# Gated cross-attention, then a two-expert routed feed-forward layer with normalisation

A Trainium2 kernel in raw Bass, and a series of changes to it. Each change is traced through the code, then its result is given.

The first part runs 32 pairs of batch rows through a software pipeline in which `skewed` gives each engine its own lags, so that one iteration holds stages of several pairs. PE does the transposes, scores, gate and routing matmuls into named PSUM banks, ACT copies them out and evaluates Exp and Tanh, the vector engine reduces and combines, and Pool and SP add, load and store. The second part sorts the tokens into 120 tiles by their pair of experts, gathers their records, runs both expert layers and scatters the rows to the output. Order between engines comes from counting semaphores, most of which rise once per pair or unit, and from the order of each engine's own queue. Buffers are rings of one, two, four or eight slots, and `free` makes a writer wait until an old slot has been read.

## The inputs

The reference program's inputs, by name, type and shape:

~~~text
x: float32 [64, 128, 128]
ctx_1024: float32 [64, 77, 128]
L0_xattn_q_w: float32 [128, 128]
L0_xattn_k_w: float32 [128, 128]
L0_xattn_norm_w: float32 [128]
L0_xattn_gate_w: float32 [128, 128]
L0_xattn_gate_b: float32 [128]
L0_ffn_gate_W: float32 [128, 8]
L0_ffn_gate_b: float32 [8]
L0_ffn_W1: float32 [8, 128, 256]
L0_ffn_b1: float32 [8, 256]
L0_ffn_W2: float32 [8, 256, 128]
L0_ffn_b2: float32 [8, 128]
L0_ffn_ln_gamma: float32 [128]
L0_ffn_ln_beta: float32 [128]
~~~

## The kernel

This version passes the check below. Parts that the changes do not touch are left out, as marked.

~~~python
from contextlib import ExitStack
import concourse.bass as bass
from concourse import mybir
F32 = mybir.dt.float32
BF16 = mybir.dt.bfloat16
U32 = mybir.dt.uint32
I32 = mybir.dt.int32
ALU = mybir.AluOpType
ACT = mybir.ActivationFunctionType
AX_X = mybir.AxisListType.X
B, S, D = 64, 128, 128
SC = 77
E, H = 8, 256
HH = H // 128
G = 2
NP = B // G
CODES = E * E
TILES = 120
T = S + SC
REC = 2 * D + 2
EPS_LN, EPS_RMS = 1e-5, 1e-6
NEG = -1.0e30
UNROLL = 4
TG = 2
UNITS = TILES // TG
BG = 4
PD = 4
RING = 8
ROWS = 4
SKIPPED = 1.0e6
WE = H + HH * D
def skewed(engine, count, unroll, lags, body):
    last = max(lags)
    first = -(-last // unroll) * unroll
    for i in range(first):
        body(i, i % unroll, [l for l in lags if i >= l])
    end = first + (count - first) // unroll * unroll
    with engine.Fori(first // unroll, end // unroll) as turn:
        for k in range(unroll):
            body(turn * unroll + k, k, lags)
    for i in range(end, count + last):
        body(i, i % unroll, [l for l in lags if 0 <= i - l < count])
def free(engine, semaphore, per, unit, depth):
    if isinstance(unit, int) and unit < depth:
        return
    engine.wait_ge(semaphore, (unit - (depth - 1)) * per)
def program(nc, x, ctx, q_w, k_w, norm_w, gate_w, gate_b, router_w, router_b, W1, b1, W2, b2,
            gamma, beta, out):
    stack = ExitStack()
    with stack:
        def sb(name, shape, dt=F32):
            return stack.enter_context(nc.sbuf_tensor(name, shape, dt))
        def sem(name):
            return stack.enter_context(nc.semaphore(name))
        out_rows = out.rearrange("b s d -> (b s) d")
        records = nc.dram_tensor("records", [B * S, REC], F32).ap()
# ... lines 57 to 173 left out
        def bank(name):
            return stack.enter_context(nc.psum_tensor(name, [128, 512], F32))
# ... lines 176 to 201 left out
        vs = sem("v_setup")
        s_bout, s_bin = sem("bias_parts_out"), sem("bias_parts_in")
        counts_ready, tiles_ready, tiles_f_ready, tile_end_ready = (sem("counts_ready"), sem("tiles_ready"),
                                                                    sem("tiles_f_ready"), sem("tile_end_ready"))
# ... lines 206 to 213 left out
        gather_cols, scatter_cols = sem("gather_columns_ready"), sem("scatter_columns_ready")
        gathered = [sem(f"gathered{n}") for n in range(RING * TG)]
        scattered = [sem(f"scattered{n}") for n in range(ROWS * TG)]
        records_transposed, recordsT_ready = sem("records_transposed"), sem("recordsT_ready")
# ... lines 218 to 228 left out
        SETUP_LOADS = 2 * G + 2
        parts = nc.dram_tensor("bias_parts", [3, 128 * 25], BF16).ap()
        BIAS = ((0, E * H // 128), (E * H // 128, E * D // 128), (24, 1))
        @block.sync
        def _(sp):
            def load(i, k):
                if not (isinstance(i, int) and i < 4):
                    sp.wait_ge(xh_ready, i - 3)
                    sp.wait_ge(attended, i - 3)
                sp.dma_start(x_in[:, k, :, :], x_v[i]).then_inc(x_ready[k], 16)
                sp.dma_start(c_in[:, k, :, :], c_v[i]).then_inc(x_ready[k], 16)
# ... lines 240 to 257 left out
            for (at, n), dst in zip(BIAS, (b1s[:, :, :].rearrange("t e h -> t (e h)"),
                                           b2s[:, :, :].rearrange("t e d -> t (e d)"), gbs[:, :])):
                sp.dma_start(dst, parts[:, 128 * at:128 * (at + n)]).then_inc(s_bin, 16)
            def body(i, k, live):
                if 0 in live and not (isinstance(i, int) and i < 2):
                    load(i, k)
                if isinstance(i, int) and i == 4:
                    for e in range(E):
                        sp.dma_start(We[:, e, 0:H], W1[e]).then_inc(s_we, 16)
                        sp.dma_start(We[:, e, H:WE].rearrange("p (s d) -> p s d", s=HH),
                                     W2[e].rearrange("(s p) d -> p s d", p=128)).then_inc(s_we, 16)
                if 7 in live:
# ... lines 270 to 273 left out
                    sp.dma_start(rec_v[q], rec[:, r, :, :]).then_inc(stored[r], 16)
            skewed(sp, NP, UNROLL, [0, 7], body)
            for r in range(4):
                sp.wait_ge(stored[r], 16 * (NP // 4))
        @block.gpsimd
        def _(pool):
# ... lines 280 to 283 left out
            pool.memset(rest_h[:, :], 0.0)
            pool.memset(ones_h[:, :], 1.0)
            pool.memset(zeros_h[:, :], 0.0)
            pool.memset(minus_half[:, :], -0.5)
# ... lines 288 to 303 left out
            def body(i, k, live):
                if 1 in live:
                    q, r, b = i - 1, (k - 1) % 4, (k - 1) % 2
                    if isinstance(q, int) and q == 0:
                        pool.wait_ge(s_norm_w, 16 * G)
                    pool.wait_ge(tokens_normed, q + 1)
# ... lines 310 to 316 left out
                if 3 in live:
                    q, r, b = i - 3, (k - 3) % 4, (k - 3) % 2
                    pool.wait_ge(gated_ready, q + 1)
                    pool.tensor_tensor(x1[:, b, :, :], gated[:, b, :, :], xh[:, r, :, :], ALU.add).then_inc(x1_ready, 1)
                    if isinstance(q, int) and q == 0:
                        pool.wait_ge(s_w, 16 * SETUP_LOADS)
                    pool.wait_ge(x1_ready, q + 1)
                    if not (isinstance(q, int) and q < 4):
                        pool.wait_ge(stored[r], (q - r) * 4)
                    pool.tensor_tensor(rec[:, r, :, D:2 * D], x1[:, b, :, :], beta_bc[:, :, :], ALU.add).then_inc(x1b_ready, 1)
                    pool.wait_ge(var1_ready, q + 1)
                    pool.tensor_tensor(scale1[:, b, :], var1[:, b, :], minus_half[:, 0:G], ALU.pow).then_inc(scale1_ready, 1)
            skewed(pool, NP, UNROLL, [0, 1, 3], body)
            pool.wait_ge(B_idx, 1)
            for r in range(4):
                pool.wait_ge(stored[r], 16 * (NP // 4))
            def unit(i, k, live):
                if 6 in live:
                    u, b = i - 6, k % 2
                    pool.wait_ge(varz_ready, u + 1)
                    pool.tensor_tensor(scalez[:, b, :], varz[:, b, :], minus_half[:, 0:TG], ALU.pow).then_inc(scalez_ready, 1)
                if 7 in live:
                    u, b = i - 7, (k - 7) % ROWS
                    pool.wait_ge(rows_ready, u + 1)
                    pool.nop(nofuse=True)
                    for g in range(TG):
                        n = (k - 7) % RING * TG + g
                        pool.indirect_dma_start(out_rows, bass.IndirectOffsetOnAxis(ap=scatter_now[:, n:n + 1], axis=0),
                                                row_out[:, b, g, :], None, bounds_check=B * S - 1, oob_is_err=False
                                                ).then_inc(scattered[b * TG + g], 16)
                if 1 in live:
                    u, r = i - 1, (k - 1) % RING
                    pool.wait_ge(gather_cols, u + 1)
                    free(pool, rows_ready, 1, u, RING)
                    pool.nop(nofuse=True)
                    for g in range(TG):
                        n = r * TG + g
                        pool.indirect_dma_start(tok[:, r, g, :], None, records,
                                                bass.IndirectOffsetOnAxis(ap=gather_now[:, n:n + 1], axis=0)
                                                ).then_inc(gathered[n], 16)
            skewed(pool, UNITS, RING, [1, 6, 7], unit)
            for n in range(ROWS * TG):
                pool.wait_ge(scattered[n], 16 * (UNITS // ROWS))
        @block.tensor
        def _(pe):
            pe.wait_ge(s_c, 2)
            pe.matmul(bR[:, 0:G * CODES], ones_h[:, :], zeros_h[:, :], start=True, stop=False, skip_group_check=True)
            pe.wait_ge(s_qkg, 48)
            pe.matmul(bL[:, 0:128], qw[:, :], kw[:, :], start=True, stop=True)
            pe.transpose(bL[:, 128:256], gw[:, :], ident[:, :]).then_inc(s_setup_pe, 1)
            def body(i, k, live):
                first = isinstance(i, int)
                if 1 in live:
                    q, r = i - 1, (k - 1) % 4
                    pe.wait_ge(x_ready[r], (q - r) * 8 + 32)
                    for g in range(G):
                        pe.transpose(bC[:, g * SC:(g + 1) * SC], c_in[:, r, g, :], ident[0:SC, 0:SC])
                    pe.wait_ge(tokens_normed, q + 1)
                    for g in range(G):
                        pe.transpose(bT[:, (G + g) * S:(G + g + 1) * S], h0_half[:, r, g, :], ident[:, :])
                    pe.wait_ge(vw_ready, q + 1)
                    for g in range(G):
                        mm = pe.transpose(bT[:, g * S:(g + 1) * S], vw[:, r, g, :], ident[:, :])
                    mm.then_inc(tokens_transposed, 1)
                if 4 in live:
                    q, r = i - 4, k % 4
                    pe.wait_ge(h1_ready, q + 1)
                    for g in range(G):
                        mm = pe.transpose(bH[:, g * S:(g + 1) * S], rec[:, r, g, 0:D], ident[:, :])
                    mm.then_inc(h1_transposed, 1)
                if 1 in live:
                    q, b = i - 1, (k - 1) % 2
                    if first and q == 0:
                        pe.wait_ge(s_setup_act, 1)
                    pe.wait_ge(tT_ready, q + 1)
                    pe.matmul(bC[:, G * SC:G * SC + G * S], score_m[:, :],
                              tT[:, b, 0, :, :].rearrange("p g s -> p (g s)"), start=True, stop=True).then_inc(scoremix_done, 1)
                    if first and q == 0:
                        pe.wait_ge(s_bin, 48)
                    for g in range(G):
                        pe.matmul(bZ[:, g * D:(g + 1) * D], tT[:, b, 1, g, :], gwT[:, :], start=True, stop=False)
                        mm = pe.matmul(bZ[:, g * D:(g + 1) * D], ones_h[0:3, :], gbs[:, :], start=False, stop=True)
                    mm.then_inc(gate_done, 1)
                if 2 in live:
                    q, b = i - 2, k % 2
                    pe.wait_ge(prob_ready, q + 1)
                    for g in range(G):
                        pe.transpose(bP[:, g * S:(g + 1) * S], prob[:, b, g, 0:S], ident[:, :])
                        mm = pe.transpose(bP[0:SC, (G + g) * S:(G + g + 1) * S], prob[:, b, g, S:T], ident[:, :])
                    mm.then_inc(prob_transposed, 1)
                if 1 in live:
                    q, b = i - 1, (k - 1) % 2
                    pe.wait_ge(cA_ready, q + 1)
                    for g in range(G):
                        A = cA[:, b, G * SC + g * S:G * SC + (g + 1) * S]
                        o = g * 256
                        pe.matmul(bL[:, o:o + S], A, tT[:, b, 0, g, :], start=True, stop=False)
                        pe.matmul(bL[:, o:o + S], ident_h[:, :], mask_h[:, :], start=False, stop=True)
                        mm = pe.matmul(bL[:, o + S:o + T], A, cA[:, b, g * SC:(g + 1) * SC], start=True, stop=True)
                    mm.then_inc(scores_done, 1)
                if 2 in live:
                    q, r, b = i - 2, (k - 2) % 4, k % 2
                    free(pe, diff_ready, 1, q, 1)
                    pe.wait_ge(pT_ready, q + 1)
                    for g in range(G):
                        pe.matmul(bO[:, g * D:(g + 1) * D], pTs[:, b, g, :], vw[:, r, g, :], start=True, stop=False)
                        mm = pe.matmul(bO[:, g * D:(g + 1) * D], pTc[:, b, g, :], c_in[:, r, g, :], start=False, stop=True)
                    mm.then_inc(attended, 1)
                if 6 in live:
                    q = i - 6
                    pe.wait_ge(hotR_ready, q + 1)
                    pair_hot = hot[:, bass.ts(q, G), :].rearrange("p g c -> p (g c)")
                    pe.matmul(bR[:, 0:G * CODES], rest_h[:, :], pair_hot, start=False, stop=False,
                              skip_group_check=True)
                    pe.matmul(bR[:, 0:CODES], ones_h[:, :], pair_hot[:, CODES:2 * CODES], start=False, stop=False,
                              skip_group_check=True).then_inc(rank_base_done, 1)
                if 5 in live:
                    q = i - 5
                    pe.wait_ge(hot_ready, q + 1)
                    pair_hot = hot[:, bass.ts(q, G), :].rearrange("p g c -> p (g c)")
                    pe.matmul(bR[:, 0:G * CODES], before_h[:, :], pair_hot, start=False,
                              stop=False, skip_group_check=True)
                    pe.matmul(bR[:, CODES:2 * CODES], ones_h[:, :], pair_hot[:, 0:CODES], start=False, stop=False,
                              skip_group_check=True).then_inc(rank_done, 1)
                if 4 in live:
                    q, b = i - 4, k % 2
                    pe.wait_ge(h1T_ready, q + 1)
                    for g in range(G):
                        mm = pe.matmul(bO[:, G * D + g * E:G * D + (g + 1) * E], h1T[:, b, g, :], rw[:, :],
                                       start=True, stop=True)
                    mm.then_inc(router_done, 1)
            skewed(pe, NP, UNROLL, [1, 2, 4, 5, 6], body)
            pe.wait_ge(diff_ready, NP)
            def group(i, k):
                pe.wait_ge(B_place, i + 1)
                pe.wait_ge(B_place_act, i + 1)
                for n in range(BG):
                    first, last = (isinstance(i, int) and i == at and n == at * (BG - 1) // (B // BG - 1)
                                   for at in (0, B // BG - 1))
                    mm = pe.matmul(bO[:, 0:TILES], is_place[:, k, n, :], is_tile[:, k, n, :], start=first, stop=last,
                                   skip_group_check=True)
                mm.then_inc(B_free, 1)
            for i in range(PD):
                group(i, i)
# ... lines 461 to 465 left out
            pe.wait_ge(B_col, 1)
            pe.matmul(bP[0:1, 0:128], tile_code[:, :], ident[:, :], start=True, stop=True).then_inc(B_row, 1)
            pe.wait_ge(s_we, 16 * 2 * E)
            pe.wait_ge(B_rowdone, 1)
            registers = [pe.alloc_register(f"pe_expert{n}") for n in range(4 * TG)]
            def up(dst, w, xt, e):
                for s in range(HH):
                    pe.matmul(dst[:, s * 128:(s + 1) * 128], w[:, s * 128:(s + 1) * 128], xt, start=True, stop=False)
                    mm = pe.matmul(dst[:, s * 128:(s + 1) * 128], b1s[:, bass.ds(e, 1), s * 128:(s + 1) * 128],
                                   ones_h[0:3, :], start=False, stop=True)
                return mm
            def down(dst, hT, e):
                for s in range(HH):
                    pe.matmul(dst, hT[:, s, :], We[:, bass.ds(e, 1), H + s * D:H + (s + 1) * D], start=s == 0, stop=False)
                return pe.matmul(dst, ones_h[0:3, :], b2s[:, bass.ds(e, 1), :], start=False, stop=True)
            def unit(i, k, live):
                pe.load(registers, plan[0:1, bass.ds(i, 1), :, :].rearrange("p u n g -> p (u n g)"))
                e = [pe.snap(r, min_val=0, max_val=E - 1) for r in registers]
                if 3 in live:
                    u, r = i - 3, (k - 3) % RING
                    for g in range(TG):
                        pe.wait_ge(gathered[r * TG + g], (u - r) * (16 // RING) + 16)
                        mm = pe.transpose(bT[:, g * 128:(g + 1) * 128], tok[:, r, g, 0:D], ident[:, :])
                    mm.then_inc(records_transposed, 1)
                if 4 in live:
                    u, b = i - 4, (k - 4) % 2
                    free(pe, mixed_ready, 1, u, 1)
                    pe.wait_ge(hid1_ready, u + 1)
                    for g in range(TG):
                        mm = down(bP[:, g * D:(g + 1) * D], hid1[:, b, g], e[2 * TG + g])
                    mm.then_inc(out1_done, 1)
                if 3 in live:
                    u, b = i - 3, (k - 3) % 2
                    pe.wait_ge(recordsT_ready, u + 1)
                    for g in range(TG):
                        mm = up(bC[:, g * H:(g + 1) * H], w_up1[:, b, g, :], h1t[:, b, g, :], e[g])
                    mm.then_inc(up1_done, 1)
                if 4 in live:
                    u, b = i - 4, (k - 4) % 2
                    pe.wait_ge(boost_ready, u + 1)
                    for g in range(TG):
                        mm = pe.transpose(bZ[:, g * 128:(g + 1) * 128], boost[:, b, g, :], ident[:, :])
                    mm.then_inc(boostT_done, 1)
                if 5 in live:
                    u, b = i - 5, (k - 5) % 2
                    free(pe, z_ready, TG, u, 1)
                    pe.wait_ge(hid2_ready, u + 1)
                    for g in range(TG):
                        mm = down(bR[:, g * D:(g + 1) * D], hid2[:, b, g], e[3 * TG + g])
                    mm.then_inc(out2_done, 1)
                if 4 in live:
                    u, b = i - 4, (k - 4) % 2
                    pe.wait_ge(boostT_ready, u + 1)
                    for g in range(TG):
                        mm = up(bO[:, g * H:(g + 1) * H], w_up2[:, b, g, :], boostt[:, b, g, :], e[TG + g])
                    mm.then_inc(up2_done, 1)
            skewed(pe, UNITS, RING, [3, 4, 5], unit)
        @block.scalar
        def _(act):
            for dst, src in ((qw, q_w), (kw, k_w), (gw, gate_w)):
                act.dma_start(dst[:, :], src).then_inc(s_qkg, 16)
            def body(i, k, live):
                if isinstance(i, int) and i == 1:
                    act.wait_ge(s_setup_pe, 1)
                    act.activation(score_m[:, :], bL[:, 0:128], ACT.Copy, scale=D ** -0.5)
                    act.activation(gwT[:, :], bL[:, 128:256], ACT.Copy).then_inc(s_setup_act, 1)
                if 4 in live:
                    q, r, b = i - 4, k % 4, k % 2
# ... lines 534 to 538 left out
                if 1 in live:
                    q, b = i - 1, (k - 1) % 2
                    act.wait_ge(tokens_transposed, q + 1)
                    act.activation(tT[:, b].rearrange("p a g s -> p (a g s)"), bT[:, :], ACT.Copy).then_inc(tT_ready, 1)
                if 2 in live:
                    q, b = i - 2, k % 2
                    act.wait_ge(max_ready, q + 1)
                    for g in range(G):
                        a = act.activation(prob[:, b, g, :], bL[:, g * 256:g * 256 + T], ACT.Exp,
                                           bias=negmax[:, b, g:g + 1], accum_out=denom[:, b, g:g + 1])
                    a.then_inc(prob_ready, 1)
                if 4 in live:
                    q, b = i - 4, k % 2
                    act.wait_ge(h1_transposed, q + 1)
                    act.activation(h1T[:, b].rearrange("p g s -> p (g s)"), bH[:, 0:G * S], ACT.Copy).then_inc(h1T_ready, 1)
                if 1 in live:
                    q, b = i - 1, (k - 1) % 2
                    act.wait_ge(scoremix_done, q + 1)
                    act.activation(cA[:, b, :], bC[:, 0:G * SC + G * S], ACT.Copy).then_inc(cA_ready, 1)
                if 2 in live:
                    q, b = i - 2, k % 2
                    act.wait_ge(prob_transposed, q + 1)
                    act.activation(pTs[:, b].rearrange("p g s -> p (g s)"), bP[:, 0:G * S], ACT.Copy, scale=0.5)
                    act.activation(pTc[:, b].rearrange("p g s -> p (g s)"), bP[0:SC, G * S:2 * G * S],
                                   ACT.Copy, scale=0.5).then_inc(pT_ready, 1)
                if 0 in live:
                    q, r, b = i, k, k % 2
                    act.wait_ge(shift_ready, q + 1)
                    for g in range(G):
                        for n, dst in enumerate((normed[:, b, g, :], h0_half[:, r, g, :])):
                            a = act.activation(dst, x_in[:, r, g, :], ACT.Identity,
                                               bias=shift[:, b, n, g:g + 1], scale=scale[:, b, n, g:g + 1])
                    a.then_inc(tokens_normed, 1)
                if 1 in live:
                    q, r = i - 1, (k - 1) % 4
                    act.wait_ge(gate_done, q + 1)
                    act.activation(tanh_z[:, r].rearrange("p g d -> p (g d)"), bZ[:, 0:G * D], ACT.Tanh).then_inc(tanh_ready, 1)
                if 5 in live:
                    q, b = i - 5, (k - 5) % 2
                    act.wait_ge(ldiff_ready, q + 1)
                    act.activation(lexp[:, b].rearrange("p g e -> p (g e)"), ldiff[:, b].rearrange("p g e -> p (g e)"),
                                   ACT.Exp).then_inc(lexp_ready, 1)
            skewed(act, NP, UNROLL, [0, 1, 2, 4, 5], body)
            act.wait_ge(B_rank, 1)
            def group(i, k):
                free(act, B_free, 1, i, PD)
                for n in range(BG - 1):
                    a = act.activation(distance[:, k, n, :], codes_f[:, :], ACT.Square, scale=-1.0,
                                       bias=place[:, bass.ds(i * BG + n, 1)])
                a.then_inc(B_distance, 1)
                act.wait_ge(B_distance, i + 1)
                act.activation(is_place[:, k, 0:BG - 1, :].rearrange("p n c -> p (n c)"),
                               distance[:, k].rearrange("p n c -> p (n c)"), ACT.Relu, scale=-1.0,
                               bias=ones_f[:, 0:1]).then_inc(B_place_act, 1)
            for i in range(PD):
                group(i, i)
            with act.Fori(1, B // BG // PD) as turn:
                for k in range(PD):
                    group(turn * PD + k, k)
            act.wait_ge(s_we, 16 * 2 * E)
            act.wait_ge(B_rowdone, 1)
            registers = [act.alloc_register(f"act_expert{n}") for n in range(2 * TG)]
            def weights(dst, e):
                return act.activation(dst, We[:, bass.ds(e, 1), 0:H], ACT.Copy)
            def unit(i, k, live):
                act.load(registers, plan[0:1, bass.ds(i + 1, 1), 0:2, :].rearrange("p u n g -> p (u n g)"))
                e = [act.snap(r, min_val=0, max_val=E - 1) for r in registers]
# ... lines 606 to 617 left out
                if 4 in live:
                    u, b = i - 4, (k - 4) % 2
                    act.wait_ge(boostT_done, u + 1)
                    act.activation(boostt[:, b].rearrange("p g t -> p (g t)"), bZ[:, 0:TG * 128], ACT.Copy).then_inc(boostT_ready, 1)
                if 3 in live:
                    b = (k - 3) % 2
                    for g in range(TG):
                        weights(w_up2[:, b, g, :], e[TG + g])
                if 4 in live:
                    u, b = i - 4, (k - 4) % 2
                    act.wait_ge(up2_done, u + 1)
                    act.activation(hid2[:, b].rearrange("p g s t -> p (g s t)"), bO[:, :], ACT.Relu).then_inc(hid2_ready, 1)
            skewed(act, UNITS, RING, [2, 3, 4], unit)
        @block.vector
        def _(dve):
            def body(i, k, live):
                if 2 in live:
                    q, b = i - 2, k % 2
                    dve.wait_ge(scores_done, q + 1)
                    dve.tensor_reduce(negmax[:, b, :], bL[:, :].rearrange("p (g t) -> p g t", g=G)[:, :, 0:T],
                                      AX_X, ALU.max, negate=True).then_inc(max_ready, 1)
                if 0 in live:
                    q, r = i, k
# ... lines 641 to 659 left out
                if 0 in live:
                    dve.wait_ge(stats_ready, i + 1)
                    if 3 not in live:
                        dve.nop(nofuse=True)
                if 3 in live:
                    q, b = i - 3, (k - 3) % 2
# ... lines 666 to 670 left out
                    for g in range(G):
                        v = dve.bn_aggr(mv[:, b, g, :], stats[:, g, :])
                    v.then_inc(mv_ready, 1)
                if 6 in live:
                    q = i - 6
                    dve.wait_ge(rank_done, q + 1)
                    dve.tensor_tensor(hotR[:, :, :], bR[:, 0:G * CODES].rearrange("p (g c) -> p g c", g=G),
                                      hot[:, bass.ts(q, G), :], ALU.mult).then_inc(hotR_ready, 1)
                if 0 in live:
                    q, b = i, k % 2
                    dve.wait_ge(mv_ready, q + 1)
                    dve.tensor_scalar(var_ab[:, b, 0, :], mv[:, b, :, 1], 1.0 + EPS_RMS, EPS_RMS * EPS_LN,
                                      ALU.mult, ALU.add)
                    dve.tensor_scalar(var_ab[:, b, 1, :], mv[:, b, :, 1], EPS_LN, 4.0, ALU.add, ALU.mult).then_inc(var_ready, 1)
                if 3 in live:
                    q, r, b = i - 3, (k - 3) % 4, (k - 3) % 2
                    dve.wait_ge(attended, q + 1)
                    dve.wait_ge(rden_ready, q + 1)
                    for g in range(G):
                        v = dve.scalar_tensor_tensor(diff[:, g, :], bO[:, g * D:(g + 1) * D], rden[:, g:g + 1],
                                                     h0_half[:, r, g, :], ALU.mult, ALU.subtract)
                    v.then_inc(diff_ready, 1)
                if 6 in live:
                    q, b = i - 6, k % 2
                    dve.wait_ge(hotR_ready, q + 1)
                    dve.tensor_reduce(rank[:, bass.ts(q, G)], hotR[:, :, :], AX_X, ALU.add).then_inc(rank_ready, 1)
                    dve.wait_ge(lexp_ready, q + 1)
                    dve.tensor_reduce(lsum[:, :], lexp[:, b, :, :], AX_X, ALU.add).then_inc(lsum_ready, 1)
                if 3 in live:
                    q, r, b = i - 3, (k - 3) % 4, (k - 3) % 2
                    dve.wait_ge(diff_ready, q + 1)
                    dve.scalar_tensor_tensor(gated[:, b, :, :], tanh_z[:, r, :, :], 1.0, diff[:, :, :],
                                             ALU.add, ALU.mult).then_inc(gated_ready, 1)
                if 5 in live:
                    q, b = i - 5, (k - 5) % 2
                    dve.wait_ge(lg_ready, q + 1)
                    dve.nop(nofuse=True)
                    for g in range(G):
                        v = dve.max(top[:, g, :], lg[:, g, :])
                    v.then_inc(top_ready, 1)
                if 6 in live:
                    q, r = i - 6, (k - 6) % 4
                    dve.wait_ge(lsum_ready, q + 1)
                    dve.reciprocal(rec[:, r, :, 2 * D:2 * D + 1], lsum[:, :].unsqueeze(2)).then_inc(weight1_ready, 1)
                if 5 in live:
                    q, b = i - 5, (k - 5) % 2
                    dve.wait_ge(top_ready, q + 1)
                    dve.tensor_tensor(ldiff[:, b, :, :], top[:, :, :], top[:, :, 0:1].to_broadcast([128, G, E]),
                                      ALU.subtract).then_inc(ldiff_ready, 1)
                    for g in range(G):
                        v = dve.max_index(topi[:, g, :], top[:, g, :], lg[:, g, :])
                    v.then_inc(topi_ready, 1)
                if 6 in live:
                    q, r, b = i - 6, (k - 6) % 4, k % 2
                    dve.wait_ge(weight1_ready, q + 1)
                    dve.tensor_tensor(rec[:, r, :, 2 * D + 1:2 * D + 2], rec[:, r, :, 2 * D:2 * D + 1],
                                      lexp[:, b, :, 1:2], ALU.mult).then_inc(weights_ready, 1)
                if 0 in live:
                    q, b = i, k % 2
                    dve.wait_ge(scales_ready, q + 1)
                    dve.scalar_tensor_tensor(shift[:, b, :, :], mv[:, b, :, 0].unsqueeze(1).to_broadcast([128, 2, G]), -1.0,
# ... lines 732 to 743 left out
                if 3 in live:
# ... lines 745 to 749 left out
                    dve.wait_ge(stats1_ready, q + 1)
                    dve.nop(nofuse=True)
                    for g in range(G):
                        v = dve.bn_aggr(mv1[:, b, g, :], stats1[:, g, :])
                    v.then_inc(mv1_ready, 1)
                    dve.wait_ge(mv1_ready, q + 1)
                    dve.tensor_scalar(var1[:, b, :], mv1[:, b, :, 1], EPS_LN, None, ALU.add).then_inc(var1_ready, 1)
                if isinstance(i, int) and i == 0:
                    split_biases()
            def split_biases():
# ... lines 760 to 770 left out
                dve.tensor_copy(part0[:, 2, :], rest2[:, :]).then_inc(V_part, 1)
            skewed(dve, NP, UNROLL, [0, 1, 2, 3, 4, 5, 6], body)
            dve.wait_ge(rank_base_done, NP)
            dve.wait_ge(s_c, 3)
# ... lines 775 to 812 left out
            def group(i, k):
                free(dve, B_free, 1, i, PD)
                n = BG - 1
                dve.tensor_scalar(is_place[:, k, n, :], codes_f[:, :], place[:, bass.ds(i * BG + n, 1)], None, ALU.is_equal)
                for n in range(BG):
                    v = dve.tensor_scalar(is_tile[:, k, n, :], codes_f[:, 0:TILES], tile_of[:, bass.ds(i * BG + n, 1)],
                                          token_f[:, bass.ds(i * BG + n, 1)], ALU.is_equal, ALU.mult)
                v.then_inc(B_place, 1)
# ... lines 821 to 834 left out
            for n, lag, op, by in ((0, 3, ALU.logical_shift_right, 3), (1, 4, ALU.bitwise_and, E - 1),
                                   (2, 4, ALU.logical_shift_right, 3), (3, 5, ALU.bitwise_and, E - 1)):
                v = dve.tensor_scalar(plan[:, lag:lag + UNITS, n, :],
                                      tile_row[:, 0:TILES].rearrange("p (u g) -> p u g", g=TG), by, None, op)
            v.then_inc(B_rowdone, 1)
            dve.wait_ge(B_idx, 1)
            def unit(i, k, live):
                if 0 in live:
                    u, r = i, k
                    if k % 2 == 0:
                        free(dve, records_transposed, 1, u, RING - 1)
                        dve.tensor_copy(gather_now[:, r * TG:(r + 2) * TG],
                                        gather_at[:, bass.ds(u * TG, 2 * TG)]).then_inc(gather_cols, 2)
                if 4 in live:
                    u, r, b = i - 4, (k - 4) % RING, (k - 4) % 2
                    dve.wait_ge(out1_done, u + 1)
                    dve.scalar_tensor_tensor(boost[:, b], bP[:, 0:TG * D].rearrange("p (g d) -> p g d", g=TG), 0.5,
# ... lines 852 to 889 left out
            skewed(dve, UNITS, RING, [0, 4, 5, 6], unit)
            dve.wait_ge(scatter_cols, UNITS // 2)
_INS = ["x", "ctx_1024", "L0_xattn_q_w", "L0_xattn_k_w", "L0_xattn_norm_w", "L0_xattn_gate_w", "L0_xattn_gate_b",
        "L0_ffn_gate_W", "L0_ffn_gate_b", "L0_ffn_W1", "L0_ffn_b1", "L0_ffn_W2", "L0_ffn_b2", "L0_ffn_ln_gamma",
        "L0_ffn_ln_beta"]
_OUTS = [((B, S, D), "float32")]
def kernel(**inputs):
# ... lines 897 to 901 left out
    for name in _INS:
        a = np.ascontiguousarray(inputs[name])
        arrays[f"in_{name}_dram"] = a
        args.append(nc.dram_tensor(f"in_{name}_dram", a.shape, mybir.dt.from_np(a.dtype), kind="ExternalInput").ap())
    for n, (shape, dtype) in enumerate(_OUTS):
        args.append(nc.dram_tensor(f"out_{n}_dram", shape, mybir.dt.from_np(np.dtype(dtype)), kind="ExternalOutput").ap())
# ... lines 908 to 911 left out
~~~

## The check

Each version is built for the chip and then run in the instruction-level simulator with its race detector on. The run must end, and the outputs must be finite and agree with the reference within bounds. A version can fail by a data race (a PSUM bank conflict among them), a semaphore race, a deadlock, NaN or inf, wrong values, a read of memory that it has not written, or a refusal by the build. The simulator fills memory that was never written with NaN and refuses most reads of bytes that still belong to an earlier tile.

## Change 1, to the kernel above

This one passes the check and is taken as given; a later change starts from it.

~~~diff
--- before.py
+++ after.py
@@ -391,6 +391,8 @@
                     pe.wait_ge(tT_ready, q + 1)
                     pe.matmul(bC[:, G * SC:G * SC + G * S], score_m[:, :],
                               tT[:, b, 0, :, :].rearrange("p g s -> p (g s)"), start=True, stop=True).then_inc(scoremix_done, 1)
+                if 2 in live:
+                    q, b = i - 2, k % 2
                     if first and q == 0:
                         pe.wait_ge(s_bin, 48)
                     for g in range(G):
@@ -569,8 +571,8 @@
                             a = act.activation(dst, x_in[:, r, g, :], ACT.Identity,
                                                bias=shift[:, b, n, g:g + 1], scale=scale[:, b, n, g:g + 1])
                     a.then_inc(tokens_normed, 1)
-                if 1 in live:
-                    q, r = i - 1, (k - 1) % 4
+                if 2 in live:
+                    q, r = i - 2, (k - 2) % 4
                     act.wait_ge(gate_done, q + 1)
                     act.activation(tanh_z[:, r].rearrange("p g d -> p (g d)"), bZ[:, 0:G * D], ACT.Tanh).then_inc(tanh_ready, 1)
                 if 5 in live:
@@ -698,6 +700,7 @@
                     dve.tensor_reduce(lsum[:, :], lexp[:, b, :, :], AX_X, ALU.add).then_inc(lsum_ready, 1)
                 if 3 in live:
                     q, r, b = i - 3, (k - 3) % 4, (k - 3) % 2
+                    dve.wait_ge(tanh_ready, q + 1)
                     dve.wait_ge(diff_ready, q + 1)
                     dve.scalar_tensor_tensor(gated[:, b, :, :], tanh_z[:, r, :, :], 1.0, diff[:, :, :],
                                              ALU.add, ALU.mult).then_inc(gated_ready, 1)
~~~

## Change 2, to the kernel above

~~~diff
--- before.py
+++ after.py
@@ -391,6 +391,8 @@
                     pe.wait_ge(tT_ready, q + 1)
                     pe.matmul(bC[:, G * SC:G * SC + G * S], score_m[:, :],
                               tT[:, b, 0, :, :].rearrange("p g s -> p (g s)"), start=True, stop=True).then_inc(scoremix_done, 1)
+                if 2 in live:
+                    q, b = i - 2, k % 2
                     if first and q == 0:
                         pe.wait_ge(s_bin, 48)
                     for g in range(G):
@@ -698,6 +700,7 @@
                     dve.tensor_reduce(lsum[:, :], lexp[:, b, :, :], AX_X, ALU.add).then_inc(lsum_ready, 1)
                 if 3 in live:
                     q, r, b = i - 3, (k - 3) % 4, (k - 3) % 2
+                    dve.wait_ge(tanh_ready, q + 1)
                     dve.wait_ge(diff_ready, q + 1)
                     dve.scalar_tensor_tensor(gated[:, b, :, :], tanh_z[:, r, :, :], 1.0, diff[:, :, :],
                                              ALU.add, ALU.mult).then_inc(gated_ready, 1)
~~~

The change moves the gate matmuls on PE to lag 2, leaves the Tanh on ACT at lag 1, and adds a tanh_ready wait before gated. Two things are to be checked: whether PE can reach the matmuls that raise gate_done without a tT_ready that ACT raises only after its gate_done wait, and whether tT[:, b, 1] still holds the pair those matmuls read.

ACT's queue is strict FIFO. In iteration q + 1 it raises `tT_ready` to q + 1, then `cA_ready` and `tokens_normed`, and only then meets `act.wait_ge(gate_done, q + 1)`. On PE the matmuls into `bZ` for pair q now stand in iteration q + 2, below the lag-1 block, whose `pe.wait_ge(tT_ready, q + 1)` is there for the next pair and asks for q + 2.

Take pair 0. PE completes iteration 1, since `tT_ready` and `cA_ready` reach 1 above the Tanh. ACT then parks on `gate_done` at 1, with the count 0. PE, in iteration 2, parks on `tT_ready` at 2, with the count 1. The second `tT_ready` is the copy of `bT` in ACT's iteration 2, behind the parked Tanh. The first `gate_done` is behind PE's wait. Each needs the other.

`tT[:, b, 1]` has two slots. Pair q + 2 takes pair q's slot after `tokens_transposed` reaches q + 3, which PE raises in iteration q + 3, behind these matmuls. The slot is safe, but the matmuls never issue.

Verdict: it deadlocks.

Result: the version deadlocked.

~~~text
DeadlockException: Deadlock detected!
simulate(): machine quiescent with 66 timeline(s) still parked — deadlock:
  core 0 I-300: parked on SemWait { wait: SyncWait { sync_type: semaphore, id: 124, ant_name: Some("tokens_normed"), wait_mode: sem_ge_imm, wait_value: Some(3), wait_reg: None }, receive_overhead_ns: 35 }
  core 0 I-302: parked on DeviceAcquire { device: Engine { engine: Pool, component: WAIT_STAGE }, role: OTHER, parts: DeviceParts { mask: 65535, mode: 0 } }
  core 0 I-304: parked on DeviceAcquire { device: Engine { engine: Pool, component: WAIT_STAGE }, role: OTHER, parts: DeviceParts { mask: 65535, mode: 0 } }
  core 0 I-306: parked on DeviceAcquire { device: Engine { engine: Pool, component: WAIT_STAGE }, role: OTHER, parts: DeviceParts { mask: 65535, mode: 0 } }
[cut]
~~~

## Change 3, on top of change 1

~~~diff
--- before.py
+++ after.py
@@ -391,8 +391,6 @@
                     pe.wait_ge(tT_ready, q + 1)
                     pe.matmul(bC[:, G * SC:G * SC + G * S], score_m[:, :],
                               tT[:, b, 0, :, :].rearrange("p g s -> p (g s)"), start=True, stop=True).then_inc(scoremix_done, 1)
-                if 2 in live:
-                    q, b = i - 2, k % 2
                     if first and q == 0:
                         pe.wait_ge(s_bin, 48)
                     for g in range(G):
~~~

The change returns the gate matmuls on PE to lag 1, while the Tanh on ACT stays at lag 2 and the tanh_ready wait before gated stays. Two things are to be checked: whether some wait on PE orders each pair's matmuls into bZ after the previous pair's Tanh has read it, and whether the tanh_ready wait covers the tanh_z slot that gated reads.

Every pair uses columns 0 to 255 of the one bank `bZ`. PE writes pair q there in iteration q + 1, right behind `pe.wait_ge(tT_ready, q + 1)`. ACT raises that count in its iteration q + 1, above the Tanh of pair q - 1, which at lag 2 stands lower in the same iteration. So PE does not wait for that Tanh.

ACT, however, waits for PE. Above the Tanh, iteration q + 1 holds the `prob_transposed` wait for pair q - 1, and PE raises that count below the gate matmuls of pair q. Matmuls complete in program order, as the Trainium skill's "PSUM — Partial Sum Buffer" states. The Tanh of pair q - 1 therefore always finds pair q's logits, whose first matmul has `start=True`.

The slot of `tanh_z` is q % 4 both in the Tanh, `(k - 2) % 4`, and in the gated read, `(k - 3) % 4`, and `tanh_ready` rises once per pair. The wait covers the right slot, but its contents belong to the next pair. Pairs 0 to 30 are gated wrongly, in a fixed order rather than a race.

Verdict: it gives wrong values.

Result: the version gave wrong values.

~~~text
output 0 (64, 128, 128): relative error 1.318e-01 (under 2e-2 is asked for); farthest at (26, 92, 43): 2.195239543914795 for -3.200617790222168
~~~

## Change 4, to the kernel above

~~~diff
--- before.py
+++ after.py
@@ -698,6 +698,7 @@
                     dve.tensor_reduce(lsum[:, :], lexp[:, b, :, :], AX_X, ALU.add).then_inc(lsum_ready, 1)
                 if 3 in live:
                     q, r, b = i - 3, (k - 3) % 4, (k - 3) % 2
+                    dve.wait_ge(tanh_ready, q + 1)
                     dve.wait_ge(diff_ready, q + 1)
                     dve.scalar_tensor_tensor(gated[:, b, :, :], tanh_z[:, r, :, :], 1.0, diff[:, :, :],
                                              ALU.add, ALU.mult).then_inc(gated_ready, 1)
~~~

The change adds a wait on tanh_ready before the vector engine combines tanh_z with diff into gated. Two things are to be checked: whether ACT can raise tanh_ready to q + 1 without anything the vector engine issues after this wait, and whether tanh_z[:, r] holds pair q, not a later pair, from that wait until the read ends.

The vector engine computes diff for pair q earlier in the same iteration q + 3, behind `dve.wait_ge(attended, q + 1)`. PE raises `attended` after `pe.wait_ge(pT_ready, q + 1)`, and ACT raises that `pT_ready` in iteration q + 2. The Tanh of pair q stands in ACT's iteration q + 1, ahead of it on a strict FIFO queue. When the vector engine reaches the new wait, that Tanh has already met its own waits, so `tanh_ready` reaches q + 1 without any later vector instruction.

`tanh_z` has four slots, and pair q + 4 is the next writer of slot q % 4. Its Tanh waits for `gate_done` at q + 5, raised in PE iteration q + 5. Before that, in iteration q + 4, PE passes `free(pe, diff_ready, 1, q, 1)` for pair q + 2, which asks for q + 2. That count comes from the diff of pair q + 1, one vector iteration after the gated read. The vector queue is strict FIFO, and the Trainium skill's "VectorE: DVE Perf Modes" shows an op's last input consumed before the drain that ends it. Between the read and that diff the vector engine also waits for a later result of its own, `dve.wait_ge(mv1_ready, q + 1)`, so the read has ended.

Verdict: it passes the check.

Result: the version passed the check.
